# A change to a kernel

A Trainium2 kernel in Tile for eight cores. Each change is traced through the code before it is run; then its result is given, and at the end why.

## The inputs

From the reference program:

~~~python
kernel_name = 'mk_seq_preln_d1_jaxref_r8_6cd500'
~~~

The reference program's inputs, by name, type and shape, before any split over the cores:

~~~text
L0_attn_x: bfloat16 [4, 512, 256]
L0_attn_Wq: bfloat16 [256, 256]
L0_attn_Wk: bfloat16 [256, 256]
L0_attn_Wv: bfloat16 [256, 256]
L0_attn_Wo: bfloat16 [256, 256]
L0_attn_lq1: bfloat16 [8]
L0_attn_lk1: bfloat16 [8]
L0_attn_lq2: bfloat16 [8]
L0_attn_lk2: bfloat16 [8]
L0_ffn_router_weight: bfloat16 [16, 256]
L0_ffn_e_bias: bfloat16 [16]
L0_ffn_w_up: bfloat16 [16, 256, 128]
L0_ffn_w_down: bfloat16 [16, 128, 256]
L0_ffn_shared_up: bfloat16 [256, 512]
L0_ffn_shared_down: bfloat16 [512, 256]
~~~

## The kernel

This version passes the check below.

~~~python
import math
import numpy as np
import concourse.bass as bass
import concourse.tile as tile
from concourse import mybir
from concourse.libnrt import PhysicalAddress, get_dma_mask_from_physical, logical_to_physical_core_id
BF = mybir.dt.bfloat16
F32 = mybir.dt.float32
I16 = mybir.dt.int16
ALU = mybir.AluOpType
AF = mybir.ActivationFunctionType
AX = mybir.AxisListType
LAMBDA_INIT = 0.8 - 0.6 * math.exp(-0.3 * 12)
EPS = 1e-5
N_WARM = 8
PE_, ACT_, DVE_ = mybir.EngineType.PE, mybir.EngineType.Activation, mybir.EngineType.DVE
def route(k, node, logical):
    first = logical - logical % 8
    phys = [logical_to_physical_core_id(first + r, node, trn_type="TRN2") for r in range(8)]
    masks = []
    for p in phys:
        free = get_dma_mask_from_physical(p, phys[0])
        masks.append(sum(1 << e for e in range(16) if free >> e & 1))
    rank = logical % 8
    assert phys[rank] == k % 128
    return rank, PhysicalAddress.from_phys(phys[0]), masks[rank], sum(m.bit_count() for m in masks)
def input_shard_spec():
    return {"L0_attn_x": (("core_a", "core_b"), None, None)}
def _mask_table():
    k = np.arange(128)[:, None]
    i = np.arange(64)[None, :]
    big = np.float32(3.3895e38)
    return np.stack([np.where(k <= 2 * i + h, big, np.float32(0)) for h in range(2)]).astype(np.float32)
def kernel(tc, ins, outs):
    nc = tc.nc
    out = outs[0]
    x = ins["L0_attn_x"]
    pid = nc.partition_id()
    h = pid % 2
    mask_dram = nc.inline_tensor(_mask_table(), name="mask_tab")
    hv = np.zeros((128, 8), np.float32)
    for p in range(128):
        hv[p, (p % 32) // 8] = 8 ** -0.5
        hv[p, 4 + p // 32] = 1.0
    hv_dram = nc.inline_tensor(hv, name="hv_tab")
    tie_dram = nc.inline_tensor((-np.arange(16, dtype=np.float32) * 2.0 ** -22)[None], name="tie_tab")
    from contextlib import ExitStack
    with ExitStack() as es:
        cst = es.enter_context(tc.sbuf_pool(name="cst", bufs=1))
        wk = es.enter_context(tc.sbuf_pool(name="wk", bufs=2))
        pp = es.enter_context(tc.sbuf_pool(name="pp", bufs=8))
        psc = es.enter_context(tc.psum_pool(name="psc", bufs=2))
        ppo = es.enter_context(tc.psum_pool(name="ppo", bufs=1))
        ppd = es.enter_context(tc.psum_pool(name="ppd", bufs=1))
        pms = es.enter_context(tc.psum_pool(name="pms", bufs=2))
        nc.scalar.preload_act_table_set("natural_log_exp_and_others")
        zt = cst.tile([128, 512], BF, name="zt")
        nc.vector.memset(zt[:], 0.0)
        pz_ = ppo.tile([128, 512], F32, name="po")
        for i in range(N_WARM):
            nc.tensor.matmul(pz_[:], lhsT=zt[:, 0:128], rhs=zt[:], start=True, stop=True)
        xt = cst.tile([128, 4, 256], BF, name="xt")
        xv = x[0].rearrange("(t p) d -> p t d", p=128)
        nc.sync.dma_start(out=xt[:, 0:2], in_=xv[:, 0:2])
        nc.scalar.dma_start(out=xt[:, 2:4], in_=xv[:, 2:4])
        def load_w(name, eng, rows, cols):
            t = cst.tile([128, rows // 128, cols], BF, name=name)
            eng.dma_start(out=t[:], in_=ins[name].rearrange("(k p) c -> p k c", p=128))
            return t
        wq = load_w("L0_attn_Wq", nc.sync, 256, 256)
        wkk = load_w("L0_attn_Wk", nc.scalar, 256, 256)
        hvt = cst.tile([128, 8], F32, name="hvt")
        nc.sync.dma_start(out=hvt[:], in_=hv_dram[:])
        wv = load_w("L0_attn_Wv", nc.sync, 256, 256)
        lv = cst.tile([128, 4, 8], BF, name="lv")
        for i, n in enumerate(("L0_attn_lq1", "L0_attn_lk1", "L0_attn_lq2", "L0_attn_lk2")):
            nc.sync.dma_start(out=lv[:, i], in_=ins[n][:].partition_broadcast(128))
        ident = cst.tile([128, 128], BF, name="ident")
        nc.gpsimd.memset(ident[:], 1.0)
        nc.gpsimd.affine_select(
            out=ident[:], in_=ident[:], pattern=[[-1, 128]], compare_op=ALU.is_equal,
            fill=0.0, base=0, channel_multiplier=1,
        )
        epst = cst.tile([128, 1], F32, name="epst")
        nc.vector.memset(epst[:], EPS)
        lnli = cst.tile([128, 1], F32, name="lnli")
        nc.vector.memset(lnli[:], math.log(1.0 - LAMBDA_INIT))
        mask = cst.tile([128, 64], BF, name="mask")
        nc.gpsimd.dma_start(out=mask[:], in_=mask_dram[bass.ds(h, 1)].rearrange("o k i -> (o k) i"))
        VA = cst.tile([128, 4, 16, 17], BF, name="VA")
        nc.gpsimd.memset(VA[:, :, :, 16:17], 1.0)
        PZ = []
        for i in range(2):
            pz = cst.tile([128, 16, 128], BF, name=f"PZ{i}")
            nc.gpsimd.memset(pz[:, :, 0:64], 0.0)
            PZ.append(pz)
        wup = cst.tile([128, 2, 20, 128], BF, name="wup")
        wupv = ins["L0_ffn_w_up"].rearrange("e (k p) i -> p k e i", p=128)
        wo = load_w("L0_attn_Wo", nc.sync, 256, 256)
        for k in range(2):
            nc.sync.dma_start(out=wup[:, k, 0:16], in_=wupv[:, k])
        rw = cst.tile([16, 256], BF, name="rw")
        nc.sync.dma_start(out=rw[:], in_=ins["L0_ffn_router_weight"][:, :])
        nc.sync.dma_start(
            out=wup[:, :, 16:20].rearrange("p k e i -> p k (e i)"),
            in_=ins["L0_ffn_shared_up"].rearrange("(k p) i -> p k i", p=128),
        )
        wdn = cst.tile([128, 20, 256], BF, name="wdn")
        nc.sync.dma_start(out=wdn[:, 0:16], in_=ins["L0_ffn_w_down"].rearrange("e i d -> i e d"))
        nc.sync.dma_start(
            out=wdn[:, 16:20], in_=ins["L0_ffn_shared_down"].rearrange("(e i) d -> i e d", i=128)
        )
        bias = cst.tile([128, 16], BF, name="bias")
        nc.sync.dma_start(out=bias[:], in_=ins["L0_ffn_e_bias"][:].partition_broadcast(128))
        tie = cst.tile([128, 16], F32, name="tie")
        nc.sync.dma_start(out=tie[:], in_=tie_dram[0].partition_broadcast(128))
        xq = cst.tile([128, 2, 256], BF, name="xq")
        xqv = x[0].rearrange("(u p hh) d -> u p hh d", u=2, hh=2)
        for u in range(2):
            nc.gpsimd.dma_start(out=xq[:, u], in_=xqv[u][:, bass.ds(h, 1)].rearrange("p o d -> p (o d)"))
        every = cst.tile([128, 2, 8, 256], BF, name="every")
        nc.sync.dma_start(
            out=every[:].rearrange("p u (a b) d -> p (u a) (b d)", b=2),
            in_=zt[:].unsqueeze(1).to_broadcast([128, 8, 512]),
        )
        xT = cst.tile([128, 2, 512], BF, name="xT")
        KT = cst.tile([128, 2, 512], BF, name="KT")
        KM = cst.tile([128, 2, 4, 512], BF, name="KM")
        nc.gpsimd.memset(KM[:, :, :, 256:512], 0.0)
        QM = cst.tile([128, 2, 4, 256], BF, name="QM")
        mv1 = cst.tile([128, 4, 2], F32, name="mv1")
        ln1 = cst.tile([128, 4], F32, name="ln1")
        rs1 = cst.tile([128, 4], F32, name="rs1")
        st1 = cst.tile([128, 4, 6], F32, name="st1")
        def p_stats(t):
            nc.vector.bn_stats(out=st1[:, t], in_=xt[:, t])
        def p_rstd(u):
            for t in (2 * u, 2 * u + 1):
                nc.vector.bn_aggr(out=mv1[:, t], in_=st1[:, t])
            s = slice(2 * u, 2 * u + 2)
            nc.scalar.activation(out=ln1[:, s], in_=mv1[:, s, 1], func=AF.Ln, bias=epst[:])
            nc.scalar.activation(out=rs1[:, s], in_=ln1[:, s], func=AF.Exp, scale=-0.5)
        def p_xT(u):
            xh = wk.tile([128, 2, 256], BF, name="xh")
            pt = pms.tile([128, 2, 256], BF, name="ms")
            for t in range(2):
                tt = 2 * u + t
                nc.vector.tensor_scalar(
                    out=xh[:, t], in0=xt[:, tt], scalar1=mv1[:, tt, 0:1], scalar2=rs1[:, tt : tt + 1],
                    op0=ALU.subtract, op1=ALU.mult,
                )
                for k in range(2):
                    nc.tensor.transpose(
                        pt[:, k, 128 * t : 128 * t + 128], xh[:, t, 128 * k : 128 * k + 128], ident[:]
                    )
            us = slice(256 * u, 256 * u + 256)
            nc.vector.tensor_copy(out=xT[:, :, us], in_=pt[:])
        xTd = xT[:].rearrange("p k (i hh) -> p k i hh", hh=2)
        def p_kq(u, c, pk, pq):
            us = slice(256 * u, 256 * u + 256)
            uq = slice(128 * u, 128 * u + 128)
            cs = slice(128 * c, 128 * c + 128)
            for k in range(2):
                nc.tensor.matmul(
                    pk, lhsT=wkk[:, k, cs], rhs=xT[:, k, us], start=(k == 0), stop=(k == 1),
                )
            for k in range(2):
                nc.tensor.matmul(
                    pq, lhsT=wq[:, k, cs], rhs=xTd[:, k, uq, bass.ds(h, 1)],
                    start=(k == 0), stop=(k == 1),
                )
        def p_q_masked(u, c, pq):
            nc.vector.tensor_tensor(
                out=QM[:, c, :, 128 * u : 128 * u + 128], in0=pq.unsqueeze(1).to_broadcast([128, 4, 128]),
                in1=hvt[:, 0:4].unsqueeze(2).to_broadcast([128, 4, 128]), op=ALU.mult,
            )
        def p_v(u, eng):
            pv = pms.tile([128, 2, 256], F32, name="ms")
            for t in range(2):
                for k in range(2):
                    nc.tensor.matmul(
                        pv[:, t], lhsT=xT[:, k, 256 * u + 128 * t : 256 * u + 128 * t + 128],
                        rhs=wv[:, k], start=(k == 0), stop=(k == 1),
                    )
            eng(out=VA[:, 2 * u : 2 * u + 2, :, 0:16], in_=pv[:].rearrange("p t (v e) -> p t v e", e=16))
        with tc.manual_schedule(engines={PE_, ACT_, DVE_}):
            p_stats(0)
            p_stats(1)
            p_rstd(0)
            p_stats(2)
            p_stats(3)
            p_xT(0)
            pk0 = pms.tile([128, 256], F32, name="ms")
            pq0 = ppd.tile([128, 128], F32, name="pd")
            p_kq(0, 0, pk0[:], pq0[:])
            for r in range(4):
                nc.scalar.activation(
                    out=KM[:, 0, r, 0:256], in_=pk0[:], func=AF.Copy, scale=hvt[:, 4 + r : 5 + r],
                )
            p_q_masked(0, 0, pq0[:])
            p_rstd(1)
            pk1 = pms.tile([128, 256], F32, name="ms")
            pq1 = ppo.tile([128, 128], F32, name="po")
            p_kq(0, 1, pk1[:], pq1[:])
            p_q_masked(0, 1, pq1[:])
            nc.vector.tensor_copy(out=KT[:, 1, 0:256], in_=pk1[:])
            p_v(0, nc.vector.tensor_copy)
            for r in range(4):
                nc.vector.tensor_scalar(
                    out=KM[:, 1, r, 0:256], in0=KT[:, 1, 0:256], scalar1=hvt[:, 4 + r : 5 + r], scalar2=None,
                    op0=ALU.mult,
                )
        def prep1():
            p_xT(1)
            pk = pms.tile([128, 2, 256], F32, name="ms")
            pq = ppd.tile([128, 2, 128], F32, name="pd")
            for c in range(2):
                p_kq(1, c, pk[:, c], pq[:, c])
            nc.vector.tensor_copy(out=KT[:, :, 256:512], in_=pk[:])
            for c in range(2):
                p_q_masked(1, c, pq[:, c])
            for r in range(4):
                rs_ = slice(32 * r, 32 * r + 32)
                nc.gpsimd.tensor_copy(out=KM[rs_, :, r, 256:512], in_=KT[rs_, :, 256:512])
            p_v(1, nc.vector.tensor_copy)
        nlam = cst.tile([128, 1], F32, name="nlam")
        wrT = cst.tile([128, 2, 16], BF, name="wrT")
        biast = cst.tile([128, 16], F32, name="biast")
        def small_consts():
            lp = cst.tile([128, 2, 8], F32, name="lp")
            lvv = lv[:].rearrange("p (a b) e -> p a b e", b=2)
            nc.gpsimd.tensor_tensor(out=lp[:], in0=lvv[:, :, 0], in1=lvv[:, :, 1], op=ALU.mult)
            ls = cst.tile([128, 2], F32, name="ls")
            nc.vector.tensor_reduce(out=ls[:], in_=lp[:], axis=AX.X, op=ALU.add)
            le = cst.tile([128, 2], F32, name="le")
            nc.scalar.activation(out=le[:], in_=ls[:], func=AF.Exp)
            nc.vector.scalar_tensor_tensor(
                out=nlam[:], in0=le[:, 1:2], scalar=-LAMBDA_INIT, in1=le[:, 0:1],
                op0=ALU.add, op1=ALU.subtract,
            )
            pr = pms.tile([128, 2, 16], BF, name="ms")
            for k in range(2):
                nc.tensor.transpose(pr[:, k], rw[:, 128 * k : 128 * k + 128], ident[0:16, 0:16])
            nc.vector.tensor_scalar(out=wrT[:], in0=pr[:], scalar1=-1.0, scalar2=None, op0=ALU.mult)
            nc.gpsimd.tensor_tensor(out=biast[:], in0=bias[:], in1=tie[:], op=ALU.add)
        rms_ss = cst.tile([128, 2, 16], F32, name="rms_ss")
        att = cst.tile([128, 2, 16, 16], F32, name="att")
        y = cst.tile([128, 2, 256], BF, name="y")
        def attention(u, c):
            def apply_mask(ap, n, pool):
                m = mask[:].unsqueeze(1).to_broadcast([128, n, 64])
                if not pool:
                    nc.vector.tensor_tensor(out=ap, in0=ap, in1=m, op=ALU.min)
                else:
                    i = ap.bitcast(I16)
                    nc.gpsimd.tensor_tensor(out=i, in0=i, in1=m.bitcast(I16), op=ALU.min)
            po = ppo.tile([128, 16, 17], F32, name="po")
            started = [False]
            def pv_mm(P, j, kb, hd):
                nc.tensor.matmul(
                    po[:, hd], lhsT=P[:, j], rhs=VA[:, kb, 8 * c + hd // 2],
                    start=not started[0], stop=True, skip_group_check=True,
                )
                started[0] = True
            def odd_unit(kb):
                ps = psc.tile([128, 4, 4, 64], F32, name="sc")
                for r in range(4):
                    nc.tensor.matmul(
                        ps[:, r], lhsT=KM[:, c, r, 128 * kb : 128 * kb + 128],
                        rhs=QM[:, c, :, 128 * u + 64 : 128 * u + 128],
                        start=True, stop=True,
                    )
                P = PZ[c]
                nc.scalar.activation(
                    out=P[:, :, 64:128], in_=ps[:].rearrange("p r v q -> p (r v) q"), func=AF.Exp,
                )
                apply_mask(P[:, :, 64:128], 16, True)
                for hd in range(16):
                    pv_mm(P, hd, kb, hd)
            def full_unit(kb, rp):
                ps = psc.tile([128, 2, 512], F32, name="sc")
                for rr in range(2):
                    nc.tensor.matmul(
                        ps[:, rr], lhsT=KM[:, c, 2 * rp + rr, 128 * kb : 128 * kb + 128],
                        rhs=QM[:, c, :, 128 * u : 128 * u + 128],
                        start=True, stop=True,
                    )
                P = pp.tile([128, 8, 128], BF, name="P")
                nc.scalar.activation(
                    out=P[:].rearrange("p a q -> p (a q)"),
                    in_=ps[:].rearrange("p a n -> p (a n)"), func=AF.Exp,
                )
                if kb == 2 * u:
                    apply_mask(P[:, :, 0:64], 8, u == 1)
                for j in range(8):
                    pv_mm(P, j, kb, 8 * rp + j)
            def norm(rp):
                hs = slice(8 * rp, 8 * rp + 8)
                rec = wk.tile([128, 8], F32, name="rec")
                nc.vector.reciprocal(out=rec[:], in_=po[:, hs, 16])
                on = wk.tile([128, 8, 16], F32, name="on")
                nc.vector.tensor_tensor(
                    out=on[:], in0=po[:, hs, 0:16],
                    in1=rec[:].unsqueeze(2).to_broadcast([128, 8, 16]), op=ALU.mult,
                )
                onv = on[:].rearrange("p (a s) e -> p a s e", s=2)
                vs = slice(8 * c + 4 * rp, 8 * c + 4 * rp + 4)
                av = att[:, u, vs]
                nc.vector.scalar_tensor_tensor(
                    out=av, in0=onv[:, :, 1], scalar=nlam[:, 0:1], in1=onv[:, :, 0],
                    op0=ALU.mult, op1=ALU.add,
                )
                sq = wk.tile([128, 4, 16], F32, name="sq")
                nc.vector.tensor_tensor(out=sq[:], in0=av, in1=av, op=ALU.mult)
                nc.vector.tensor_reduce(out=rms_ss[:, u, vs], in_=sq[:], axis=AX.X, op=ALU.add)
            if u == 0:
                full_unit(0, 0)
                full_unit(0, 1)
                odd_unit(1)
                return norm
            else:
                odd_unit(3)
                for kb in (2, 1, 0):
                    full_unit(kb, 0)
                    if kb == 0:
                        norm(0)
                    full_unit(kb, 1)
                norm(1)
        def att_scale(u):
            lnr = wk.tile([128, 16], F32, name="lnr")
            nc.scalar.activation(out=lnr[:], in_=rms_ss[:, u], func=AF.Ln, scale=1.0 / 16, bias=epst[:])
            rr_ = wk.tile([128, 16], F32, name="rr_")
            nc.scalar.activation(out=rr_[:], in_=lnr[:], func=AF.Exp, scale=-0.5, bias=lnli[:])
            an = wk.tile([128, 16, 16], BF, name="an")
            nc.vector.tensor_tensor(
                out=an[:], in0=att[:, u], in1=rr_[:].unsqueeze(2).to_broadcast([128, 16, 16]), op=ALU.mult
            )
            return an
        class St:
            pass
        def post_a(u):
            S = St()
            S.u = u
            S.tail = u == 1
            pool, tag = (psc, "sc") if S.tail else (pms, "ms")
            an = att_scale(u)
            anf = an[:].rearrange("p v e -> p (v e)")
            pa = pool.tile([128, 2, 128], BF, name=tag)
            for k in range(2):
                nc.tensor.transpose(pa[:, k], anf[:, 128 * k : 128 * k + 128], ident[:])
            aT = wk.tile([128, 2, 128], BF, name="aT")
            nc.vector.tensor_copy(out=aT[:], in_=pa[:])
            pw = pool.tile([128, 256], F32, name=tag)
            for k in range(2):
                nc.tensor.matmul(pw[:], lhsT=aT[:, k], rhs=wo[:, k], start=(k == 0), stop=(k == 1))
            x1 = S.x1 = wk.tile([128, 256], F32, name="x1")
            nc.vector.tensor_tensor(out=x1[:], in0=pw[:], in1=xq[:, u], op=ALU.add)
            st = wk.tile([128, 6], F32, name="st")
            mv = wk.tile([128, 2], F32, name="mv")
            nc.vector.bn_stats(out=st[:], in_=x1[:])
            nc.vector.bn_aggr(out=mv[:], in_=st[:])
            xh = wk.tile([128, 2, 256], BF, name="x2hl")
            nc.vector.tensor_scalar(out=xh[:, 0], in0=x1[:], scalar1=mv[:, 0:1], scalar2=None, op0=ALU.subtract)
            nc.vector.scalar_tensor_tensor(
                out=xh[:, 1], in0=x1[:], scalar=mv[:, 0:1], in1=xh[:, 0], op0=ALU.subtract, op1=ALU.subtract,
            )
            ln = wk.tile([128, 1], F32, name="ln")
            nc.scalar.activation(out=ln[:], in_=mv[:, 1:2], func=AF.Ln, bias=epst[:])
            rs = wk.tile([128, 1], F32, name="rs")
            nc.scalar.activation(out=rs[:], in_=ln[:], func=AF.Exp, scale=-0.5)
            rs2 = S.rs2 = wk.tile([128, 1], F32, name="rs2")
            nc.scalar.activation(out=rs2[:], in_=ln[:], func=AF.Exp, scale=-1.0)
            x2T = S.x2T = wk.tile([128, 2, 2, 128], BF, name="x2T")
            px = pool.tile([128, 2, 2, 128], BF, name=tag)
            for s in range(2):
                for k in range(2):
                    nc.tensor.transpose(px[:, s, k], xh[:, s, 128 * k : 128 * k + 128], ident[:])
                if S.tail and s == 0:
                    nc.scalar.copy(out=x2T[:, s], in_=px[:, s])
                else:
                    nc.vector.tensor_copy(out=x2T[:, s], in_=px[:, s])
            plg = pool.tile([128, 16], F32, name=tag)
            for i, (s, k) in enumerate(((0, 0), (0, 1), (1, 0), (1, 1))):
                nc.tensor.matmul(plg[:], lhsT=x2T[:, s, k], rhs=wrT[:, k], start=(i == 0), stop=(i == 3))
            ex = wk.tile([128, 16], F32, name="ex")
            nc.scalar.activation(out=ex[:], in_=plg[:], func=AF.Exp, scale=rs[:, 0:1])
            scr = wk.tile([128, 16], F32, name="scr")
            nc.vector.tensor_scalar(out=ex[:], in0=ex[:], scalar1=1.0, scalar2=None, op0=ALU.add)
            nc.vector.reciprocal(out=scr[:], in_=ex[:])
            s8 = wk.tile([128, 4, 2, 4], F32, name="s8")
            nc.vector.tensor_tensor(
                out=s8[:], in0=scr[:].rearrange("p (g o e) -> p g o e", g=4, o=1).to_broadcast([128, 4, 2, 4]),
                in1=biast[:].rearrange("p (g o e) -> p g o e", g=4, o=1).to_broadcast([128, 4, 2, 4]), op=ALU.add,
            )
            s8f = s8[:].rearrange("p g o e -> p g (o e)")
            prs = wk.tile([128, 4, 2, 4], F32, name="prs")
            for d in range(2):
                nc.vector.tensor_tensor(
                    out=prs[:, :, d], in0=s8f[:, :, 0:4], in1=s8f[:, :, 1 + d : 5 + d], op=ALU.add
                )
            gs = wk.tile([128, 8], F32, name="gs")
            nc.gpsimd.memset(gs[:, 4:8], -1e30)
            nc.vector.tensor_reduce(
                out=gs[:, 0:4], in_=prs[:].rearrange("p g d e -> p g (d e)"), axis=AX.X, op=ALU.max
            )
            g8 = wk.tile([128, 8], F32, name="g8")
            nc.vector.max(out=g8[:], in_=gs[:])
            gm = wk.tile([128, 4], F32, name="gm")
            nc.vector.tensor_scalar(out=gm[:], in0=gs[:, 0:4], scalar1=g8[:, 1:2], scalar2=None, op0=ALU.is_ge)
            ms_ = wk.tile([128, 4, 4], F32, name="ms_")
            nc.vector.tensor_tensor(
                out=ms_[:], in0=s8f[:, :, 0:4], in1=gm[:].unsqueeze(2).to_broadcast([128, 4, 4]), op=ALU.mult
            )
            msf = ms_[:].rearrange("p a b -> p (a b)")
            nc.vector.tensor_tensor(out=msf, in0=msf, in1=tie[:], op=ALU.add)
            m8 = wk.tile([128, 8], F32, name="m8")
            nc.vector.max(out=m8[:], in_=msf)
            cb = S.cb = wk.tile([128, 16], BF, name="cb")
            den = wk.tile([128, 1], F32, name="den")
            nc.vector.scalar_tensor_tensor(
                out=cb[:], in0=msf, scalar=m8[:, 1:2], in1=scr[:], op0=ALU.is_ge, op1=ALU.mult,
                accum_out=den[:],
            )
            w = S.w = wk.tile([128, 1], F32, name="w")
            nc.vector.tensor_scalar(out=den[:], in0=den[:], scalar1=1e-20, scalar2=None, op0=ALU.add)
            nc.vector.reciprocal(out=den[:], in_=den[:])
            nc.vector.tensor_tensor(out=w[:], in0=den[:], in1=rs2[:], op=ALU.mult)
            return S
        def post_up(S):
            tail = S.tail
            pd = S.pd = ppd.tile([128, 2, 256], F32, name="pd")
            n_g = 8 if tail else 4
            S.acts = []
            for e0, n in [(16, 4)] + [(e0, n_g) for e0 in range(0, 16, n_g)]:
                ph = (psc if tail else pms).tile([128, n, 128], F32, name="sc" if tail else "ms")
                for e in range(n):
                    for k in range(2):
                        nc.tensor.matmul(
                            ph[:, e], lhsT=wup[:, k, e0 + e], rhs=S.x2T[:, 0, k],
                            start=(k == 0), stop=(k == 1),
                        )
                r = wk.tile([128, n, 128], BF, name="r", bufs=6)
                q = wk.tile([128, n, 128], BF, name="q", bufs=6)
                if tail:
                    nc.scalar.activation(out=r[:], in_=ph[:], func=AF.Relu)
                    if e0 == 16:
                        nc.vector.tensor_tensor(out=q[:], in0=r[:], in1=r[:], op=ALU.mult)
                    else:
                        nc.scalar.activation(out=q[:], in_=r[:], func=AF.Square)
                else:
                    nc.vector.tensor_scalar(out=r[:], in0=ph[:], scalar1=0.0, scalar2=None, op0=ALU.max)
                    nc.gpsimd.tensor_tensor(out=q[:], in0=r[:], in1=r[:], op=ALU.mult)
                if e0 == 16:
                    for e in range(4):
                        nc.tensor.matmul(
                            pd[:, 1], lhsT=q[:, e], rhs=wdn[:, 16 + e], start=(e == 0), stop=(e == 3),
                            skip_group_check=True,
                        )
                    x1s = S.x1s = wk.tile([128, 256], F32, name="x1s")
                    nc.vector.scalar_tensor_tensor(
                        out=x1s[:], in0=pd[:, 1], scalar=S.rs2[:, 0:1], in1=S.x1[:], op0=ALU.mult, op1=ALU.add,
                    )
                else:
                    S.acts += [(e1, q[:, e1 - e0 : e1 - e0 + 4]) for e1 in range(e0, e0 + n_g, 4)]
        def post_down(S):
            for e1, q in S.acts:
                pc = pms.tile([128, 4, 128], F32, name="ms")
                for e in range(4):
                    nc.tensor.matmul(
                        pc[:, e], lhsT=S.cb[:, e1 + e : e1 + e + 1].to_broadcast([128, 128]), rhs=ident[:],
                        start=True, stop=True,
                    )
                a = wk.tile([128, 4, 128], BF, name="a")
                if S.tail and e1 >= 4:
                    cbt = wk.tile([128, 4, 128], BF, name="cbt")
                    nc.scalar.copy(out=cbt[:], in_=pc[:])
                    nc.vector.tensor_tensor(out=a[:], in0=q, in1=cbt[:], op=ALU.mult)
                else:
                    nc.vector.tensor_tensor(out=a[:], in0=q, in1=pc[:], op=ALU.mult)
                for e in range(4):
                    nc.tensor.matmul(
                        S.pd[:, 0], lhsT=a[:, e], rhs=wdn[:, e1 + e], start=False,
                        stop=(e1 + e == 15), skip_group_check=True,
                    )
            nc.vector.scalar_tensor_tensor(
                out=y[:, S.u], in0=S.pd[:, 0], scalar=S.w[:, 0:1], in1=S.x1s[:], op0=ALU.mult, op1=ALU.add,
            )
        norm = attention(0, 0)
        prep1()
        small_consts()
        norm(0)
        norm(1)
        norm = attention(0, 1)
        norm(0)
        norm(1)
        S0 = post_a(0)
        attention(1, 0)
        attention(1, 1)
        post_up(S0)
        post_down(S0)
        S1 = post_a(1)
        post_up(S1)
        post_down(S1)
        ov = out.rearrange("b (u p hh) d -> u p b (hh d)", u=2, hh=2)
        with tc.collective(replica_groups=[list(range(8))], shared_outs=[every[:]], sems=2) as cc:
            for u in range(2):
                for arm in tc.SwitchCoreId([mybir.EngineType.Pool], n=256):
                    rank, root, mask_, total = route(int(arm), arm.node_id_4, arm.logical)
                    cc.remote_dma(
                        every[:, u, rank], y[:, u], remote_sem=cc.sems[u], pid=root.pnc,
                        routing_id=root.rid, dma_engine_mask=mask_,
                    )
                    if rank == 0:
                        cc.wait_inc(cc.sems[u], total, acquire=[every[:, u]])
            for u in range(2):
                (nc.sync, nc.scalar)[u].dma_start(
                    out=ov[u], in_=every[:, u].rearrange("p (b hh) d -> p b (hh d)", hh=2)
                )
~~~

## The check

Each version is built for the chip and then run in the instruction-level simulator with its race detector on. The run must end, and the outputs must be finite and agree with the reference within bounds. A version can fail by a data race, a semaphore race, a deadlock, NaN or inf, wrong values, a read of memory that it has not written, or a refusal by the build. The simulator fills memory that was never written with NaN and refuses most reads of bytes that still belong to an earlier tile. Tile gives a tile its slot at its first write; tiles of one tag take their slots in the order in which the code first writes them, while other ready work may be reordered; a deadlock over slots is found when the kernel is built. The race detector takes semaphore waits and drains, with what follows from them, as order. Queue order serves between TensorE's matmuls and transposes, except in the row-tile case below; on another engine it does not order a compute instruction's write after an earlier compute instruction's read, whatever the distance. It also counts as data races, when nothing orders them, two engines on one PSUM bank and 32-partition quadrant, reads included; two matmuls from different row tiles of one tiling mode into one bank and quadrant; and two Pool instructions in which different Q7 cores both read or both write the same 16 partitions, the cores being counted from each operand's start partition. A wait on an engine's compute instruction covers its earlier compute instructions. Most reads of SBUF or PSUM bytes last written under another tensor's name are refused, padding included.

## Change 1, to the kernel above

~~~diff
--- before.py
+++ after.py
@@ -140,33 +140,33 @@
             s = slice(2 * u, 2 * u + 2)
             nc.scalar.activation(out=ln1[:, s], in_=mv1[:, s, 1], func=AF.Ln, bias=epst[:])
             nc.scalar.activation(out=rs1[:, s], in_=ln1[:, s], func=AF.Exp, scale=-0.5)
-        def p_xT(u):
+        def p_xhat(u):
             xh = wk.tile([128, 2, 256], BF, name="xh")
-            pt = pms.tile([128, 2, 256], BF, name="ms")
             for t in range(2):
                 tt = 2 * u + t
                 nc.vector.tensor_scalar(
                     out=xh[:, t], in0=xt[:, tt], scalar1=mv1[:, tt, 0:1], scalar2=rs1[:, tt : tt + 1],
                     op0=ALU.subtract, op1=ALU.mult,
                 )
+            return xh
+        def p_T(xh, pt):
+            for t in range(2):
                 for k in range(2):
                     nc.tensor.transpose(
                         pt[:, k, 128 * t : 128 * t + 128], xh[:, t, 128 * k : 128 * k + 128], ident[:]
                     )
-            us = slice(256 * u, 256 * u + 256)
-            nc.vector.tensor_copy(out=xT[:, :, us], in_=pt[:])
         xTd = xT[:].rearrange("p k (i hh) -> p k i hh", hh=2)
-        def p_kq(u, c, pk, pq):
-            us = slice(256 * u, 256 * u + 256)
-            uq = slice(128 * u, 128 * u + 128)
-            cs = slice(128 * c, 128 * c + 128)
+        def p_k(u, c, pk):
             for k in range(2):
                 nc.tensor.matmul(
-                    pk, lhsT=wkk[:, k, cs], rhs=xT[:, k, us], start=(k == 0), stop=(k == 1),
-                )
+                    pk, lhsT=wkk[:, k, 128 * c : 128 * c + 128], rhs=xT[:, k, 256 * u : 256 * u + 256],
+                    start=(k == 0), stop=(k == 1),
+                )
+        def p_q(u, c, pq):
             for k in range(2):
                 nc.tensor.matmul(
-                    pq, lhsT=wq[:, k, cs], rhs=xTd[:, k, uq, bass.ds(h, 1)],
+                    pq, lhsT=wq[:, k, 128 * c : 128 * c + 128],
+                    rhs=xTd[:, k, 128 * u : 128 * u + 128, bass.ds(h, 1)],
                     start=(k == 0), stop=(k == 1),
                 )
         def p_q_masked(u, c, pq):
@@ -189,21 +189,30 @@
             p_rstd(0)
             p_stats(2)
             p_stats(3)
-            p_xT(0)
+            xh0 = p_xhat(0)
+            pt0 = pms.tile([128, 2, 256], BF, name="ms")
+            p_T(xh0, pt0)
+            p_rstd(1)
+            nc.vector.tensor_copy(out=xT[:, :, 0:256], in_=pt0[:])
             pk0 = pms.tile([128, 256], F32, name="ms")
             pq0 = ppd.tile([128, 128], F32, name="pd")
-            p_kq(0, 0, pk0[:], pq0[:])
+            p_k(0, 0, pk0[:])
+            p_q(0, 0, pq0[:])
             for r in range(4):
                 nc.scalar.activation(
                     out=KM[:, 0, r, 0:256], in_=pk0[:], func=AF.Copy, scale=hvt[:, 4 + r : 5 + r],
                 )
             p_q_masked(0, 0, pq0[:])
-            p_rstd(1)
+            xh1 = p_xhat(1)
             pk1 = pms.tile([128, 256], F32, name="ms")
             pq1 = ppo.tile([128, 128], F32, name="po")
-            p_kq(0, 1, pk1[:], pq1[:])
+            p_k(0, 1, pk1[:])
+            p_q(0, 1, pq1[:])
             p_q_masked(0, 1, pq1[:])
+            pt1 = ppd.tile([128, 2, 256], BF, name="pd")
+            p_T(xh1, pt1)
             nc.vector.tensor_copy(out=KT[:, 1, 0:256], in_=pk1[:])
+            nc.vector.tensor_copy(out=xT[:, :, 256:512], in_=pt1[:])
             p_v(0, nc.vector.tensor_copy)
             for r in range(4):
                 nc.vector.tensor_scalar(
@@ -211,22 +220,24 @@
                     op0=ALU.mult,
                 )
         def prep1():
-            p_xT(1)
+            pq = ppd.tile([128, 2, 128], F32, name="pd")
             pk = pms.tile([128, 2, 256], F32, name="ms")
-            pq = ppd.tile([128, 2, 128], F32, name="pd")
             for c in range(2):
-                p_kq(1, c, pk[:, c], pq[:, c])
+                p_q(1, c, pq[:, c])
+            for c in range(2):
+                p_k(1, c, pk[:, c])
             nc.vector.tensor_copy(out=KT[:, :, 256:512], in_=pk[:])
-            for c in range(2):
-                p_q_masked(1, c, pq[:, c])
+            p_q_masked(1, 0, pq[:, 0])
             for r in range(4):
                 rs_ = slice(32 * r, 32 * r + 32)
                 nc.gpsimd.tensor_copy(out=KM[rs_, :, r, 256:512], in_=KT[rs_, :, 256:512])
+            p_q_masked(1, 1, pq[:, 1])
+            yield
             p_v(1, nc.vector.tensor_copy)
         nlam = cst.tile([128, 1], F32, name="nlam")
         wrT = cst.tile([128, 2, 16], BF, name="wrT")
         biast = cst.tile([128, 16], F32, name="biast")
-        def small_consts():
+        def lam_const():
             lp = cst.tile([128, 2, 8], F32, name="lp")
             lvv = lv[:].rearrange("p (a b) e -> p a b e", b=2)
             nc.gpsimd.tensor_tensor(out=lp[:], in0=lvv[:, :, 0], in1=lvv[:, :, 1], op=ALU.mult)
@@ -238,6 +249,7 @@
                 out=nlam[:], in0=le[:, 1:2], scalar=-LAMBDA_INIT, in1=le[:, 0:1],
                 op0=ALU.add, op1=ALU.subtract,
             )
+        def router_consts():
             pr = pms.tile([128, 2, 16], BF, name="ms")
             for k in range(2):
                 nc.tensor.transpose(pr[:, k], rw[:, 128 * k : 128 * k + 128], ident[0:16, 0:16])
@@ -246,55 +258,21 @@
         rms_ss = cst.tile([128, 2, 16], F32, name="rms_ss")
         att = cst.tile([128, 2, 16, 16], F32, name="att")
         y = cst.tile([128, 2, 256], BF, name="y")
-        def attention(u, c):
-            def apply_mask(ap, n, pool):
-                m = mask[:].unsqueeze(1).to_broadcast([128, n, 64])
-                if not pool:
-                    nc.vector.tensor_tensor(out=ap, in0=ap, in1=m, op=ALU.min)
-                else:
-                    i = ap.bitcast(I16)
-                    nc.gpsimd.tensor_tensor(out=i, in0=i, in1=m.bitcast(I16), op=ALU.min)
-            po = ppo.tile([128, 16, 17], F32, name="po")
-            started = [False]
-            def pv_mm(P, j, kb, hd):
-                nc.tensor.matmul(
-                    po[:, hd], lhsT=P[:, j], rhs=VA[:, kb, 8 * c + hd // 2],
-                    start=not started[0], stop=True, skip_group_check=True,
-                )
-                started[0] = True
-            def odd_unit(kb):
-                ps = psc.tile([128, 4, 4, 64], F32, name="sc")
-                for r in range(4):
-                    nc.tensor.matmul(
-                        ps[:, r], lhsT=KM[:, c, r, 128 * kb : 128 * kb + 128],
-                        rhs=QM[:, c, :, 128 * u + 64 : 128 * u + 128],
-                        start=True, stop=True,
-                    )
-                P = PZ[c]
-                nc.scalar.activation(
-                    out=P[:, :, 64:128], in_=ps[:].rearrange("p r v q -> p (r v) q"), func=AF.Exp,
-                )
-                apply_mask(P[:, :, 64:128], 16, True)
-                for hd in range(16):
-                    pv_mm(P, hd, kb, hd)
-            def full_unit(kb, rp):
-                ps = psc.tile([128, 2, 512], F32, name="sc")
-                for rr in range(2):
-                    nc.tensor.matmul(
-                        ps[:, rr], lhsT=KM[:, c, 2 * rp + rr, 128 * kb : 128 * kb + 128],
-                        rhs=QM[:, c, :, 128 * u : 128 * u + 128],
-                        start=True, stop=True,
-                    )
-                P = pp.tile([128, 8, 128], BF, name="P")
-                nc.scalar.activation(
-                    out=P[:].rearrange("p a q -> p (a q)"),
-                    in_=ps[:].rearrange("p a n -> p (a n)"), func=AF.Exp,
-                )
-                if kb == 2 * u:
-                    apply_mask(P[:, :, 0:64], 8, u == 1)
-                for j in range(8):
-                    pv_mm(P, j, kb, 8 * rp + j)
-            def norm(rp):
+        def apply_mask(ap, n, pool):
+            m = mask[:].unsqueeze(1).to_broadcast([128, n, 64])
+            if not pool:
+                nc.vector.tensor_tensor(out=ap, in0=ap, in1=m, op=ALU.min)
+            else:
+                i = ap.bitcast(I16)
+                nc.gpsimd.tensor_tensor(out=i, in0=i, in1=m.bitcast(I16), op=ALU.min)
+        class Half:
+            def __init__(self, u, c, order, norms):
+                self.u, self.c, self.po = u, c, None
+                self.units = [Unit(self, kb, rp) for kb, rp in order]
+                self.left = [sum(1 for t in self.units if t.rp in (None, rp)) for rp in range(2)]
+                self.norms = norms
+            def norm(self, rp):
+                u, c, po = self.u, self.c, self.po
                 hs = slice(8 * rp, 8 * rp + 8)
                 rec = wk.tile([128, 8], F32, name="rec")
                 nc.vector.reciprocal(out=rec[:], in_=po[:, hs, 16])
@@ -313,19 +291,61 @@
                 sq = wk.tile([128, 4, 16], F32, name="sq")
                 nc.vector.tensor_tensor(out=sq[:], in0=av, in1=av, op=ALU.mult)
                 nc.vector.tensor_reduce(out=rms_ss[:, u, vs], in_=sq[:], axis=AX.X, op=ALU.add)
-            if u == 0:
-                full_unit(0, 0)
-                full_unit(0, 1)
-                odd_unit(1)
-                return norm
-            else:
-                odd_unit(3)
-                for kb in (2, 1, 0):
-                    full_unit(kb, 0)
-                    if kb == 0:
-                        norm(0)
-                    full_unit(kb, 1)
-                norm(1)
+        class Unit:
+            def __init__(self, half, kb, rp):
+                self.half, self.kb, self.rp = half, kb, rp
+                self.masked = kb >= 2 * half.u
+                self.delay = 1
+                if self.masked:
+                    self.delay = 3 if half.u == 1 or rp is None else 2
+            def scores(self):
+                u, c, kb = self.half.u, self.half.c, self.kb
+                ks = slice(128 * kb, 128 * kb + 128)
+                if self.rp is None:
+                    ps = psc.tile([128, 4, 4, 64], F32, name="sc")
+                    for r in range(4):
+                        nc.tensor.matmul(
+                            ps[:, r], lhsT=KM[:, c, r, ks], rhs=QM[:, c, :, 128 * u + 64 : 128 * u + 128],
+                            start=True, stop=True,
+                        )
+                    self.P = PZ[c]
+                    P = self.P[:, :, 64:128]
+                    nc.scalar.activation(out=P, in_=ps[:].rearrange("p r v q -> p (r v) q"), func=AF.Exp)
+                    apply_mask(P, 16, True)
+                else:
+                    ps = psc.tile([128, 2, 512], F32, name="sc")
+                    for rr in range(2):
+                        nc.tensor.matmul(
+                            ps[:, rr], lhsT=KM[:, c, 2 * self.rp + rr, ks],
+                            rhs=QM[:, c, :, 128 * u : 128 * u + 128], start=True, stop=True,
+                        )
+                    self.P = pp.tile([128, 8, 128], BF, name="P")
+                    nc.scalar.activation(
+                        out=self.P[:].rearrange("p a q -> p (a q)"),
+                        in_=ps[:].rearrange("p a n -> p (a n)"), func=AF.Exp,
+                    )
+                    if self.masked:
+                        apply_mask(self.P[:, :, 0:64], 8, u == 1)
+            def pv(self):
+                H = self.half
+                first = H.po is None
+                if first:
+                    H.po = ppo.tile([128, 16, 17], F32, name="po")
+                rps = (0, 1) if self.rp is None else (self.rp,)
+                for rp in rps:
+                    for j in range(8):
+                        hd = 8 * rp + j
+                        nc.tensor.matmul(
+                            H.po[:, hd], lhsT=self.P[:, hd if self.rp is None else j],
+                            rhs=VA[:, self.kb, 8 * H.c + hd // 2],
+                            start=first, stop=True, skip_group_check=True,
+                        )
+                        first = False
+                    H.left[rp] -= 1
+                for rp in range(2):
+                    if H.left[rp] == 0 and rp not in H.norms:
+                        H.norms.append(rp)
+                        H.norm(rp)
         def att_scale(u):
             lnr = wk.tile([128, 16], F32, name="lnr")
             nc.scalar.activation(out=lnr[:], in_=rms_ss[:, u], func=AF.Ln, scale=1.0 / 16, bias=epst[:])
@@ -338,18 +358,19 @@
             return an
         class St:
             pass
-        def post_a(u):
-            S = St()
+        def post_a(S, u):
             S.u = u
             S.tail = u == 1
             pool, tag = (psc, "sc") if S.tail else (pms, "ms")
             an = att_scale(u)
             anf = an[:].rearrange("p v e -> p (v e)")
+            yield
             pa = pool.tile([128, 2, 128], BF, name=tag)
             for k in range(2):
                 nc.tensor.transpose(pa[:, k], anf[:, 128 * k : 128 * k + 128], ident[:])
             aT = wk.tile([128, 2, 128], BF, name="aT")
             nc.vector.tensor_copy(out=aT[:], in_=pa[:])
+            yield
             pw = pool.tile([128, 256], F32, name=tag)
             for k in range(2):
                 nc.tensor.matmul(pw[:], lhsT=aT[:, k], rhs=wo[:, k], start=(k == 0), stop=(k == 1))
@@ -371,6 +392,7 @@
             rs2 = S.rs2 = wk.tile([128, 1], F32, name="rs2")
             nc.scalar.activation(out=rs2[:], in_=ln[:], func=AF.Exp, scale=-1.0)
             x2T = S.x2T = wk.tile([128, 2, 2, 128], BF, name="x2T")
+            yield
             px = pool.tile([128, 2, 2, 128], BF, name=tag)
             for s in range(2):
                 for k in range(2):
@@ -379,6 +401,7 @@
                     nc.scalar.copy(out=x2T[:, s], in_=px[:, s])
                 else:
                     nc.vector.tensor_copy(out=x2T[:, s], in_=px[:, s])
+            yield
             plg = pool.tile([128, 16], F32, name=tag)
             for i, (s, k) in enumerate(((0, 0), (0, 1), (1, 0), (1, 1))):
                 nc.tensor.matmul(plg[:], lhsT=x2T[:, s, k], rhs=wrT[:, k], start=(i == 0), stop=(i == 3))
@@ -425,13 +448,14 @@
             nc.vector.tensor_scalar(out=den[:], in0=den[:], scalar1=1e-20, scalar2=None, op0=ALU.add)
             nc.vector.reciprocal(out=den[:], in_=den[:])
             nc.vector.tensor_tensor(out=w[:], in0=den[:], in1=rs2[:], op=ALU.mult)
-            return S
+            S.done = True
         def post_up(S):
             tail = S.tail
             pd = S.pd = ppd.tile([128, 2, 256], F32, name="pd")
             n_g = 8 if tail else 4
             S.acts = []
             for e0, n in [(16, 4)] + [(e0, n_g) for e0 in range(0, 16, n_g)]:
+                yield
                 ph = (psc if tail else pms).tile([128, n, 128], F32, name="sc" if tail else "ms")
                 for e in range(n):
                     for k in range(2):
@@ -485,21 +509,43 @@
             nc.vector.scalar_tensor_tensor(
                 out=y[:, S.u], in0=S.pd[:, 0], scalar=S.w[:, 0:1], in1=S.x1s[:], op0=ALU.mult, op1=ALU.add,
             )
-        norm = attention(0, 0)
-        prep1()
-        small_consts()
-        norm(0)
-        norm(1)
-        norm = attention(0, 1)
-        norm(0)
-        norm(1)
-        S0 = post_a(0)
-        attention(1, 0)
-        attention(1, 1)
-        post_up(S0)
+        F = lambda kb: [(kb, 0), (kb, 1)]
+        halves = [
+            Half(0, 0, F(0) + [(1, None)], []),
+            Half(0, 1, [(1, None)] + F(0), []),
+            Half(1, 0, F(1) + [(3, None)] + F(2) + F(0), []),
+            Half(1, 1, [(3, None)] + F(2) + F(1) + F(0), []),
+        ]
+        units = [t for H in halves for t in H.units]
+        S0, S1 = St(), St()
+        p1, a0, u0 = prep1(), post_a(S0, 0), post_up(S0)
+        steps = {
+            1: [p1], 3: [p1, lam_const], 8: [router_consts], 9: [a0], 10: [a0], 12: [a0], 13: [a0], 15: [a0, u0],
+            16: [u0], 17: [u0], 18: [u0], 19: [u0],
+        }
+        with tc.manual_schedule(engines={PE_}):
+            for i, t in enumerate(units):
+                t.scores()
+                for j in range(i):
+                    if j + units[j].delay == i:
+                        units[j].pv()
+                for f in steps.get(i, []):
+                    if callable(f):
+                        f()
+                    else:
+                        next(f, None)
+            n = len(units)
+            for j, t in enumerate(units):
+                if j + t.delay >= n:
+                    t.pv()
+        for f in (p1, a0, u0):
+            for _ in f:
+                pass
+        for _ in post_a(S1, 1):
+            pass
         post_down(S0)
-        S1 = post_a(1)
-        post_up(S1)
+        for _ in post_up(S1):
+            pass
         post_down(S1)
         ov = out.rearrange("b (u p hh) d -> u p b (hh d)", u=2, hh=2)
         with tc.collective(replica_groups=[list(range(8))], shared_outs=[every[:]], sems=2) as cc:
~~~

### Trace

1. Hunks in order.
 - `p_xT` splits into `p_xhat` (tag `xh`) and `p_T`. `p_kq` splits into `p_k` and `p_q`.
 - The prologue moves `p_rstd(1)` and the second half's normalisation and transposes into the manual block. `pt1` goes to `ppd` tag `pd`.
 - `prep1` becomes a generator with one `yield`. `small_consts` splits into `lam_const` and `router_consts`.
 - `attention` becomes classes `Half` and `Unit` with delayed `pv()`.
 - `post_a` (four yields) and `post_up` (one per group) become generators.
 - The driver runs 20 units under `manual_schedule(engines={PE_})`. After it, `post_a(S1, 1)` precedes `post_down(S0)`.

2. Prologue, PSUM slots. `pms` (2): pt0 slot 0, pk0 slot 1, pk1 slot 0, pv slot 1. `pk1` needs the copy `xT[:, :, 0:256] <- pt0`, which precedes it. `pv` needs the four ACT Copy reads of `pk0`, also earlier. `ppd` (1): pq0, then pt1, whose transposes wait for `p_q_masked(0, 0, ...)`. `ppo`: the warm-up tile, then pq1. Every predecessor's last use stands before the next tile's first write.

3. Could the three fixed queues block each other? DVE runs stats, aggr 0-1, stats 2-3, xhat0, aggr 2-3, copy pt0, mask q0, xhat1, mask q1, KT, copy pt1, V copy, KM scaling. ACT runs Ln/Exp 0, Ln/Exp 1, then the KM copies. PE runs T0, k0, q0, k1, q1, T1, V. T1 needs xhat1, which needs Ln/Exp 1, which needs aggr 2-3. Mask q1 needs k1/q1, which need only the pt0 copy and weights. There is no backward edge, so no cycle. `pt1` is [128,2,256] bf16, 1 KiB, inside one bank, and its even, dense, aligned runs put each transposed element at its own address.

4. Are the xT bytes of the second half written before use? `nc.vector.tensor_copy(out=xT[:, :, 256:512], in_=pt1[:])` precedes `prep1`'s `p_q(1, c, ...)` and `p_k(1, c, ...)`. Each column pair in `pq` and `pk` is a complete two-matmul group before the next group's start flag clears the bank's bits, so no open sum is lost.

5. Generator timing. `p1` first runs at i=1, writing QM columns 128:256 and KM 256:512. The first u=1 scores are unit 6 at i=6, and the first use of KM kb=3 is unit 8. The second `p1` at i=3 writes VA blocks 2-3. The first read of those is unit 8's pv at i=11. `lam_const` at i=3 writes `nlam` before the first `norm`. `router_consts` at i=8 writes `wrT` and `biast` before the logits.

6. Unit table. Indices 0-2 are half (0,0), 3-5 (0,1), 6-12 (1,0), 13-19 (1,1). Delays: u=0 full 2, odd 3; u=1 masked 3, others 1.
 pv times are 0→2, 1→3, 2→5, 3→6, 4→6, 5→7, 6→7, 7→8, 8→11, 9→12, 10→13, 11→12, 12→13, 13→16, 14→17, 15→18, 16→17, 17→18, 18→19, 19→20.
 The loop covers up to i=19. The trailing `if j + t.delay >= n` catches only unit 19. None is skipped or doubled.

7. Do two halves hold `po` at once, with `ppo` at one slot? Half 0 ends at i=5 and half 1 opens at i=6. At i=7 the ascending `j` runs unit 5 (closing half 1 and its norm) before unit 6 opens half 2. Half 2 closes at i=13; half 3 opens at i=16. Lifetimes do not overlap in code order, and PE follows that order, so no slot cycle arises.

8. Accumulation flags. `first = H.po is None`, then `first = False` after one matmul. Half 0's opener is unit 0, half 1's unit 3, half 2's unit 6, half 3's unit 13. The Trainium skill's PSUM page says a first matmul clears bits over the whole bank in the quadrants written, and later ones overwrite where clear and add where set. The output spans 128 partitions; 16 heads × 17 × 4 = 1088 bytes fit one bank. Only one clear per half occurs.

9. Are norms early? `left` counts per rp: half 0 [2,2], half 1 [2,2], half 2 and 3 [4,4]. Half 1: rp 0 reaches zero after units 3 and 4 at i=6, rp 1 after unit 5. Half 2: rp 0 after 6, 8, 9, 11 at i=12; rp 1 after 7, 8, 10, 12 at i=13. Each norm reads finished heads. Unit 5 and unit 12 later write the other heads of that bank while DVE may be reading; Tile serialises two engines on one bank within a tensor, and that closes the conflict.

10. Masks and coverage. `self.masked = kb >= 2 * half.u` yields kb 0 for u=0 full and kb 2 for u=1 full; kb 1 and 3 take the odd branch, always masked. Key blocks per half are 0-1 for u=0 and 0-3 for u=1. `apply_mask` runs inside `scores()`, so every pv reads after it. PZ[0] is written at i=2 and 8, read at 5 and 11; PZ[1] at 3 and 13, read at 6 and 16. At most a few `P` tiles live against eight buffers.

11. `post_a(S0)`: resumed at 9, 10, 12, 13, 15, exactly its five segments. It starts after half 1's norms at i=7. Each `pms` tile (pa, pw, px, plg) is written and consumed within one segment, so the interleaved queue never holds a slot across a later PE need. `S0.x2T`, `rs2`, `x1` exist before `post_up` uses them at 16. `u0` at 15 only makes the tile object and yields; 16-19 do groups 16, 0, 4, 8, and the drain does 12.

12. `pd` lifetimes: pq (i=1), S0.pd (first written at 16), S1.pd in `post_up(S1)`, after `post_down(S0)` reads S0.pd. `post_a(S1, 1)` moved ahead uses `psc`, not `ppd`. Tags live for both states (`x1`, `rs2`, `x2T`, `cb`, `w`, `x1s`) have two tiles for two buffers. `q` has five tiles for S0 and three for S1 against six, with S0's consumed before `post_up(S1)`. The start=False sums into `pd[:, 0]` follow the shared group's clear at `pd[:, 1]`.

13. Python names: `Half.__init__` names `Unit`, defined before `halves` is built. Generators are not callable, so the `callable(f)` test sends them to `next`. Pool's copies into KM keep the same partition slices; their KT input is written just before, and the mask and lambda work beside them touches other tiles, so no common bytes arise.

14. Weighing: no step left an unwritten read, an overlapping slot or a lost group. The riskiest new access is unit 6's write to `po` right after unit 5's at i=7; the ascending `for j in range(i)` with `H.norm(rp)` inside `pv()` closes it. What remains is unseen scheduler behaviour under a PE-only manual order. The forecast is a pass.

Verdict before the run: it passes the check (chance of passing: 86 in 100).

### Result

The version passed the check.

## Why change 1 passed

A near version read memory that it had not written, or went out of bounds:

~~~text
concourse.bass_interp.WorkerFailure: Worker process crashed during simulation: 1 (exit code 1), 2 (exit code 1), 3 (exit code 1), 4 (exit code 1), 5 (exit code 1), 6 (exit code 1), 7 (exit code 1), 8 (exit code 1)
Worker 1 raised RuntimeError: Attempt to read data for sbuf tensor nlam_247 (id: 37) accessed memory that's uninitialized
(The other workers' errors are in this exception's `raised`, and on stderr.)
~~~

From that version to this one (the hunks that bear on the fault; 7 others are left out):

~~~diff
--- before.py
+++ after.py
@@ -233,5 +238,5 @@
         wrT = cst.tile([128, 2, 16], BF, name="wrT")
         biast = cst.tile([128, 16], F32, name="biast")
-        def small_consts():
+        def lam_const():
             lp = cst.tile([128, 2, 8], F32, name="lp")
             lvv = lv[:].rearrange("p (a b) e -> p a b e", b=2)
@@ -245,4 +250,5 @@
                 op0=ALU.add, op1=ALU.subtract,
             )
+        def router_consts():
             pr = pms.tile([128, 2, 16], BF, name="ms")
             for k in range(2):
@@ -515,5 +521,5 @@
         p1, a0, u0 = prep1(), post_a(S0, 0), post_up(S0)
         steps = {
-            1: [p1], 2: [p1], 3: [p1], 6: [small_consts], 9: [a0], 10: [a0], 12: [a0], 13: [a0], 15: [a0, u0],
+            1: [p1], 3: [p1, lam_const], 8: [router_consts], 9: [a0], 10: [a0], 12: [a0], 13: [a0], 15: [a0, u0],
             16: [u0], 17: [u0], 18: [u0], 19: [u0],
         }
~~~

The tightest place is the first read of `nlam`, the scalar in `norm`'s `scalar=nlam[:, 0:1]`. Norms are no longer called by hand: `pv()` calls `H.norm(rp)` as soon as `H.left[rp]` reaches zero.

For half (0,0) the units have delays 2, 2 and 3, so their `pv()` calls come at i=2, 3 and 5. Unit 2 has `rp` None and counts for both `rp` values, so both norms are issued at i=5. Half (0,1) issues its `rp` 0 norm at i=6 and its `rp` 1 norm at i=7.

The line that keeps this right is `3: [p1, lam_const]`. It issues the write of `nlam` two trips before the first read. Tile then sees a read after a write and orders the two, although only PE is under manual order.

The near version had `6: [small_consts]`. Within a trip the `pv()` loop runs before `steps.get(i, [])`, so, with the units and delays printed for change 1, three norm calls (two at i=5, one at i=6) came ahead of the only writer in code order. A read issued before any write has nothing to wait for, and the simulator named the tensor: `nlam_247`, "uninitialized".

Splitting off `router_consts` lets its PSUM tile and the router weights stay late, at i=8. `wrT` and `biast` are first needed in the last segment of `a0`, at i=15. The deciding rule comes from the code order, the check's refusal of unwritten reads and the message.

On a chip. No chip run of this version is shown, and a pass in the simulator leaves that open.

The trace in hindsight. The forecast was right. Step 5 decided the real risk: "`lam_const` at i=3 writes `nlam` before the first `norm`". It gave no trip for that norm; step 6's table puts it at i=5, so the claim holds by two trips. Step 14 ranked the `po` handover at i=7 as riskiest, but the near version's run points to `nlam`.

Step 10 is false in "kb 1 and 3 take the odd branch, always masked". That holds for kb 1 only at u=0; at u=1 `F(1)` makes two full, unmasked units in each of halves (1,0) and (1,1). Step 1 is false in saying that `p_rstd(1)` moves into the manual block: it already stood there, and the diff only moves it earlier within the block.

The pass settles for the simulator the doubt left in step 14 about a PE-only manual order, and the slot handovers of steps 2, 7 and 12.

To carry over. When hand-placed calls become a step table with delayed consumers, compute the trip of the first consumer of each constant, and the order within a trip, and check that its writer is issued earlier in code order.
